# A change to a kernel

A Trainium2 kernel in raw Bass. Each change is traced through the code before it is run; then its result is given, and at the end why.

## The inputs

The reference program's inputs, by name, type and shape:

~~~text
x: float32 [32, 128, 128]
cond_1024: float32 [32, 128]
fside_Bx1x1024x16_0: float32 [32, 1, 128, 16]
itok_B_14_1018: int32 [32]
L0_cond_W_f: float32 [128, 128]
L0_cond_b_f: float32 [128]
L0_cond_W_i: float32 [128, 128]
L0_cond_b_i: float32 [128]
L0_cond_W_h: float32 [128, 128]
L0_cond_b_h: float32 [128]
L1_cond_W_router: float32 [8, 256]
L1_cond_router_bias: float32 [8]
L1_cond_s_w1: float32 [2, 256, 128]
L1_cond_s_w3: float32 [2, 256, 128]
L1_cond_s_w2: float32 [2, 128, 256]
L1_cond_r_w1: float32 [8, 128, 128]
L1_cond_r_w2: float32 [8, 128, 128]
L2_cond_W: float32 [128, 128]
L2_cond_fc_bias: float32 [128]
~~~

## The kernel

This version passes the check below. Parts that the changes do not touch are left out, as marked.

~~~python
import concourse.bass as bass
from concourse import mybir
from contextlib import ExitStack
B, S, D = 32, 128, 128
R = 16
E = 8
SHARED = 2
GB = 4
N = GB * S
GROUPS = B // GB
PAD = S + 1
EPS = 1e-8
KEEP = 0.8
BIG = 3.0e38
SU = SHARED * 2
NH = 6
HALF = N // 2
KEPT = 128
MIDDLE = (2, 3, 4, 5)
NM = len(MIDDLE)
APART = 4
WF, WI, WH = 0, 1, 2
W1, W3, WR = 0, SU, 2 * SU
UPS = 2 * SU + E
X_CHUNKS = ((0, 1), (1, 2), (2, 3), (3, GROUPS))
TILE = 32
COND, BIASES, ROUTER = 0, B, B + 4
ROUTE_BIAS = ROUTER + 2 * TILE
INDEX = ROUTE_BIAS + E
RANK = INDEX + 2
SMALL = RANK + E
GATE_STEPS = 23
SETUP_STEPS = 8
def build(nc, xT, small_in, vT, uD, itok, gatesT, s1T, s3T, s2T, r1T, r2T, wlT, outT):
    F32, F32R, I32 = mybir.dt.float32, mybir.dt.float32r, mybir.dt.int32
    ALU, ACT, AX = mybir.AluOpType, mybir.ActivationFunctionType, mybir.AxisListType
    gate_dram = nc.dram_tensor("gate_dram", [GROUPS, TILE, N], F32, kind="Internal").ap()
    with ExitStack() as ctx:
        def sb(name, shape, dt=F32):
            return ctx.enter_context(nc.sbuf_tensor(name, shape, dt))
        def sem(name):
            return ctx.enter_context(nc.semaphore(name))
        w_gate = sb("w_gate", [128, 3, 128])
        w_raw = sb("w_raw", [128, UPS, 128])
        w_hi = sb("w_hi", [128, UPS, 128], F32R)
        w_lo = sb("w_lo", [128, UPS, 128], F32R)
        w_down = sb("w_down", [128, SU + E, 128])
        w_gate_hi = sb("w_gate_hi", [128, 3, 128], F32R)
        w_gate_lo = sb("w_gate_lo", [128, 3, 128], F32R)
        x_hi = sb("x_hi", [128, N], F32R)
        x_lo = sb("x_lo", [128, N], F32R)
        down_hi = sb("down_hi", [128, NM, 128], F32R)
        down_lo = sb("down_lo", [128, NM, 128], F32R)
        w_lin = sb("w_lin", [128, 2 * S])
        small = sb("small", [128, SMALL])
        router = small[:, ROUTER:ROUTER + 2 * TILE].rearrange("p (h e) -> p h e", h=2)
        cond = small[:, COND:COND + B]
        biases = small[:, BIASES:BIASES + 4]
        route_bias = small[:, ROUTE_BIAS:ROUTE_BIAS + E]
        rank = small[:, RANK:RANK + E]
        index = small[:, INDEX:INDEX + 2]
        eps_col = sb("eps_col", [128, 1])
        ones = sb("ones", [128, 128])
        scan_mask = sb("scan_mask", [128, GB * PAD])
        tok_i = sb("tok_i", [128, B], I32)
        tok_f = sb("tok_f", [128, B])
        keep = sb("keep", [128, B])
        all_zero = sb("all_zero", [128, B])
        hit_a = sb("hit_a", [128, B])
        hit_b = sb("hit_b", [128, B])
        gain = sb("gain", [128, B])
        bias2 = sb("bias2", [128, B])
        route_cond = sb("route_cond", [128, GROUPS])
# ... lines 74 to 108 left out
        silu = [sb(f"silu{p}", [128, N]) for p in range(2)]
        h_shared = sb("h_shared", [128, SU, N])
        h_gated = [sb(f"h_gated{p}", [128, N]) for p in range(NH)]
        gated_hi = [sb(f"gated_hi{p}", [128, N], F32R) for p in range(NM)]
# ... lines 113 to 120 left out
        two_banks = ctx.enter_context(nc.psum_tensor("two_banks", [128, 2, N], F32))
        bank = [two_banks[:, 0, :]] + [ctx.enter_context(nc.psum_tensor(f"bank{i}", [128, N], F32)) for i in range(1, 7)]
        ACC, ROUTE, LINEAR = bank[5], bank[6], two_banks[:, 1, :]
        ROWS, PAIR = 2 * R, 2 * S
        PAIRS = ((bank[1], bank[2]), (bank[3], bank[4]), (bank[0], bank[1]), (bank[2], bank[3]))
        GATE_BANKS = (bank[4], bank[0], bank[1])
        FIRST_GATES = ((bank[4], bank[0], bank[3]), (bank[1], bank[2], ACC))
        SECOND_GATES = (bank[0], LINEAR, ACC)
        def gate_banks(g):
            return SECOND_GATES if g == 1 else GATE_BANKS
        UP = (bank[2], bank[3], bank[4], bank[0], bank[1], bank[2], bank[3], bank[4])
        LAST = (LINEAR, bank[6], bank[0], bank[1])
# ... lines 133 to 142 left out
        pool_ready, pads_ready, padding_ready = sem("pool_ready"), sem("pads_ready"), sem("padding_ready")
        keep_ready = sem("keep_ready")
        setup_step, cond_routed, route_cond_ready = sem("setup_step"), sem("cond_routed"), sem("route_cond_ready")
        shared_split, routed_split = sem("shared_split"), sem("routed_split")
        gate_weight_split, x_hi_ready, x_lo_ready = sem("gate_weight_split"), sem("x_hi_ready"), sem("x_lo_ready")
        gates_mm = sem("gates_mm")
# ... lines 149 to 174 left out
        def side(h):
            return slice(h * HALF, (h + 1) * HALF)
        def padded(h):
            return slice(h * 2 * PAD, (h + 1) * 2 * PAD)
        def pair_of(t, h):
            return t[:].rearrange("p (b s) -> p b s", b=GB)[:, 2 * h:2 * h + 2]
        def part(h, first, second):
            return (first, second)[h]
        def cols(g):
            return slice(g * N, (g + 1) * N)
        def seq(t):
            return t[:].rearrange("p (b s) -> p b s", b=GB)
        def backwards(t):
            return t[:, ::-1]
        @block.sync
        def _(sp):
            def load_x(c):
                a, b = X_CHUNKS[c]
                sp.dma_start(x_all[:, a * N:b * N], xT[:, a * N:b * N]).then_inc(x_loaded[c], 16)
            def load_lowrank(g):
                if g >= 2:
                    sp.wait_ge(lowrank_mm, 2 * g - 2)
                sp.dma_start(v_in[g % 2][:], vT[:, g * D:(g + 1) * D]).then_inc(v_loaded[g % 2], 16)
                sp.dma_start(u_in[g % 2][:], uD[:, cols(g)]).then_inc(u_loaded[g % 2], 16)
# ... lines 199 to 208 left out
            def store(g):
                sp.wait_ge(out_ready, g + 1)
                sp.dma_start(outT[:, cols(g)], out_sb[:]).then_inc(out_stored, 16)
# ... lines 212 to 214 left out
            sp.dma_start(w_lin[:], wlT).then_inc(consts_loaded, 16)
            sp.dma_start(w_raw[:, W1:W3, :], s1T).then_inc(s1_loaded, 16)
            sp.dma_start(w_raw[:, W3:WR, :], s3T).then_inc(s3_loaded, 16)
            sp.dma_start(w_raw[:, WR:UPS, :], r1T).then_inc(r1_loaded, 16)
            sp.dma_start(w_down[:, 0:SU], s2T).then_inc(down_loaded, 16)
            sp.dma_start(w_down[:, SU:], r2T).then_inc(down_loaded, 16)
            load_x(2)
            load_lowrank(1)
# ... lines 223 to 238 left out
        def _(act):
            def load_table(name):
                nc.scalar.preload_act_table_set(name)
            def first_sigmoids(h):
                act.wait_ge(part(h, half_gates, gates_mm), 1)
                nc.scalar.activation(forget[0][:, side(h)], FIRST_GATES[h][0][:, 0:HALF], ACT.Sigmoid, bias=biases[:, 0:1])\
                    .then_inc(part(h, half_forget, forget_ready), 1)
                act.wait_ge(part(h, half_gates, gates_mm), 2)
                nc.scalar.activation(inp[:, side(h)], FIRST_GATES[h][1][:, 0:HALF], ACT.Sigmoid, bias=biases[:, 1:2])\
                    .then_inc(part(h, half_inp, inp_ready), 1)
            def sigmoids(g):
                act.wait_ge(gates_mm, 3 * g + 1)
                if g >= 2:
                    act.wait_ge(forget_norm_ready, g - 1)
                nc.scalar.activation(forget[g % 2][:], gate_banks(g)[0][:], ACT.Sigmoid, bias=biases[:, 0:1])\
                    .then_inc(forget_ready, 1)
                act.wait_ge(gates_mm, 3 * g + 2)
                act.wait_ge(inp_cand_ready, g)
                nc.scalar.activation(inp[:], gate_banks(g)[1][:], ACT.Sigmoid, bias=biases[:, 1:2]).then_inc(inp_ready, 1)
            def first_logs(h):
                act.wait_ge(part(h, half_sum, gate_sum_ready), 1)
                nc.scalar.activation(log_sum[:, side(h)], gate_sum[:, side(h)], ACT.Ln, bias=eps_col[:, 0:1])\
                    .then_inc(part(h, half_log, log_sum_ready), 1)
            def first_inverses(h):
                act.wait_ge(part(h, half_log, log_sum_ready), 1)
                nc.scalar.activation(inv_sum[:, side(h)], log_sum[:, side(h)], ACT.Exp, scale=-1.0)\
                    .then_inc(part(h, half_inv, inv_sum_ready), 1)
            def inverses(g):
                act.wait_ge(gate_sum_ready, g + 1)
                nc.scalar.activation(log_sum[:], gate_sum[:], ACT.Ln, bias=eps_col[:, 0:1]).then_inc(log_sum_ready, 1)
                act.wait_ge(log_sum_ready, g + 1)
                if g >= 1:
                    act.wait_ge(new_info_ready, g)
                nc.scalar.activation(inv_sum[:], log_sum[:], ACT.Exp, scale=-1.0).then_inc(inv_sum_ready, 1)
            def first_retentions(h):
                act.wait_ge(part(h, half_norm, forget_norm_ready), 1)
                nc.scalar.activation(pair_of(log_ret, h)[:, :, 1:PAD], pair_of(forget_norm, h), ACT.Ln, bias=eps_col[:, 0:1])\
                    .then_inc(part(h, half_ret, log_ret_ready), 1)
            def first_scalings(h):
                act.wait_ge(part(h, half_cum, log_cum_ready), 1)
                for j in range(2 * h, 2 * h + 2):
                    last = nc.scalar.activation(scaling[:, j * S:(j + 1) * S], log_cum[:, j * PAD:j * PAD + S], ACT.Exp,
                                                scale=-1.0, bias=log_cum[:, j * PAD + S:(j + 1) * PAD])
                last.then_inc(part(h, half_scaling, scaling_ready), 1)
                nc.scalar.activation(pair_of(retained, h), pair_of(log_cum, h)[:, :, 1:PAD], ACT.Exp)\
                    .then_inc(part(h, half_retained, retained_ready), 1)
            def scores(g):
                act.wait_ge(route_mm, g + 1)
                if g == 0:
                    act.wait_ge(route_cond_ready, 1)
                else:
                    act.wait_ge(score_ready, g)
                nc.scalar.activation(score_rows[:], ROUTE[:, 0:S], ACT.Sigmoid, bias=route_cond[:, g:g + 1])\
                    .then_inc(score_rows_ready, 1)
            def split_x1(g):
                act.wait_ge(x1_ready, g + 1)
                nc.scalar.activation(x1_hi[g % 2][:], x1[g % 2][:], ACT.Copy).then_inc(x1_hi_ready, 1)
            def silus(g):
                for s in range(SU):
                    k = SU * g + s
                    act.wait_ge(shared_mm, k + 1)
                    if k >= 2:
                        act.wait_ge(h_shared_ready, k - 1)
                    nc.scalar.activation(silu[s % 2][:], PAIRS[s][0][:], ACT.Silu).then_inc(silu_ready, 1)
                    if s == 1 and g >= 2:
                        output(g - 2)
                    if s == 1 and g == 0:
                        split_x1(0)
                    if s == 2 and g == 0:
                        act.wait_ge(r1_loaded, 16)
                        nc.scalar.activation(w_hi[:, WR:UPS, :], w_raw[:, WR:UPS, :], ACT.Copy).then_inc(routed_split, 1)
            def gelu(g, e):
                act.wait_ge(expert_mm, E * g + e + 1)
                nc.scalar.activation(UP[e][:], UP[e][:], ACT.Gelu).then_inc(gelu_ready, 1)
            def x_high(g):
                act.wait_ge(x_loaded[len(X_CHUNKS) - 1], 16)
                if g > APART:
                    act.wait_ge(gates_mm, 3 * g)
                nc.scalar.activation(x_hi[:], x_all[:, cols(g)], ACT.Copy).then_inc(x_hi_ready, 1)
            def gated_high(g, i):
                k = E * g + MIDDLE[i]
                act.wait_ge(h_gated_ready, k + 1)
                if g >= 2:
                    act.wait_ge(down_mm, k - E + 1)
                nc.scalar.activation(gated_hi[i][:], h_gated[k % NH][:], ACT.Copy).then_inc(gated_hi_ready, 1)
            def linear(g):
                act.wait_ge(linear_mm, g + 1)
                if g == 0:
                    act.wait_ge(setup_step, SETUP_STEPS)
                for j in range(GB):
                    last = nc.scalar.activation(LINEAR[:, j * S:(j + 1) * S], LINEAR[:, j * S:(j + 1) * S], ACT.Gelu,
                                                bias=bias2[:, GB * g + j:GB * g + j + 1])
                last.then_inc(act2_ready, 1)
            def output(g):
                act.wait_ge(x3_ready, g + 1)
                if g >= 1:
                    act.wait_ge(out_stored, 16 * g)
                for j in range(GB):
                    last = nc.scalar.activation(out_sb[:, j * S:(j + 1) * S], x3[:, j * S:(j + 1) * S], ACT.Copy,
                                                scale=gain[:, GB * g + j:GB * g + j + 1])
                last.then_inc(out_ready, 1)
            load_table("sigmoid_and_others")
            act.dma_start(w_gate[:], gatesT).then_inc(wg_loaded, 16)
            act.dma_start(small[:], small_in).then_inc(small_loaded, 16)
            act.dma_start(tok_i[:], itok.partition_broadcast(128)).then_inc(tok_loaded, 16)
            act.wait_ge(small_loaded, 16)
            act.wait_ge(pads_ready, 4)
            first_sigmoids(0)
            first_sigmoids(1)
            load_table("natural_log_exp_and_others")
            first_logs(0)
            first_logs(1)
            first_inverses(0)
            first_inverses(1)
            first_retentions(0)
            first_retentions(1)
            first_scalings(0)
            first_scalings(1)
            load_table("sigmoid_and_others")
            sigmoids(1)
            scores(0)
            for g in range(GROUPS):
                nxt = g + 1 < GROUPS
                if g >= 1 and nxt:
                    load_table("natural_log_exp_and_others")
                    inverses(g + 1)
                load_table("silu_and_others")
                silus(g)
                if g == 0:
                    load_table("natural_log_exp_and_others")
                    inverses(1)
                if g + 2 < GROUPS:
                    load_table("sigmoid_and_others")
                    sigmoids(g + 2)
                load_table("gelu_and_others")
                if APART <= g + 3 < GROUPS:
                    x_high(g + 3)
                for e in range(E):
                    gelu(g, e)
                    if e == 1 and g >= 1:
                        linear(g - 1)
                    if e - 1 in MIDDLE and g >= 1:
                        gated_high(g, MIDDLE.index(e - 1))
                    if e == 5 and g == 0:
                        act.wait_ge(down_loaded, 32)
                        nc.scalar.activation(down_hi[:], w_down[:, SU + MIDDLE[0]:SU + MIDDLE[0] + NM], ACT.Copy)\
                            .then_inc(down_split, 1)
                    if e == 2 and g == 1:
                        nc.scalar.activation(w_gate_hi[:], w_gate[:], ACT.Copy).then_inc(gate_weight_split, 1)
                    if e == 2 and g >= 1 and nxt:
                        split_x1(g + 1)
                    if e == 4 and g == 0:
                        act.wait_ge(s1_loaded, 16)
                        act.wait_ge(s3_loaded, 16)
                        nc.scalar.activation(w_hi[:, W1:WR, :], w_raw[:, W1:WR, :], ACT.Copy).then_inc(shared_split, 1)
                if g == 0:
                    split_x1(1)
                if nxt:
                    load_table("sigmoid_and_others")
                    scores(g + 1)
            output(GROUPS - 2)
            for j in range(GB):
                act.wait_ge(last_linear_mm, j + 1)
                column = GB * (GROUPS - 1) + j
                nc.scalar.activation(LAST[j][:, 0:S], LAST[j][:, 0:S], ACT.Gelu, bias=bias2[:, column:column + 1])\
                    .then_inc(last_act2_ready, 1)
        @block.gpsimd
        def _(pool):
            nc.gpsimd.memset(ones[:], 1.0).then_inc(pool_ready, 1)
            nc.gpsimd.memset(gate_cols[:], 0.0).then_inc(padding_ready, 1)
            def new_infos(g):
                pool.wait_ge(inv_sum_ready, g + 1)
                pool.wait_ge(inp_cand_ready, g + 1)
                if g == 1:
                    pool.wait_ge(suffix_ready, 1)
                else:
                    pool.wait_ge(gate_step, GATE_STEPS * (g - 1) + 9)
                nc.gpsimd.tensor_tensor(new_info[:], inp_cand[:], inv_sum[:], ALU.mult).then_inc(new_info_ready, 1)
            def scale(g):
                pool.wait_ge(suffix_ready, g)
                pool.wait_ge(new_info_ready, g + 1)
                pool.wait_ge(scaled_cum_ready, g)
                nc.gpsimd.tensor_tensor(seq(scaled)[:, :, 1:PAD], seq(suffix)[:, :, 1:PAD], seq(new_info), ALU.mult)\
                    .then_inc(scaled_ready, 1)
            def add_x(g):
                pool.wait_ge(decay_ready, g)
                if g >= 2:
                    pool.wait_ge(x1_ready, g)
                    pool.wait_ge(scaled_cum_ready, g + 1)
                nc.gpsimd.tensor_tensor(seq(x_decay), seq(decay)[:, :, 1:PAD], seq(x_all[:, cols(g)]), ALU.add)\
                    .then_inc(x_decay_ready, 1)
            def split_x1(g):
                pool.wait_ge(x1_hi_ready, g + 1)
                nc.gpsimd.tensor_tensor(x1_lo[g % 2][:], x1[g % 2][:], x1_hi[g % 2][:].bitcast(F32), ALU.subtract)\
                    .then_inc(x1_lo_ready, 1)
            def gate_total(g):
                pool.wait_ge(forget_ready, g + 1)
                pool.wait_ge(inp_ready, g + 1)
                pool.wait_ge(log_sum_ready, g)
                nc.gpsimd.tensor_tensor(gate_sum[:], forget[g % 2][:], inp[:], ALU.add).then_inc(gate_sum_ready, 1)
            def first_low(g):
                k = E * g + MIDDLE[0]
                pool.wait_ge(gated_hi_ready, NM * (g - 1) + 1)
                if g >= 2:
                    pool.wait_ge(down_mm, k - E + 1)
                nc.gpsimd.tensor_tensor(gated_lo[0][:], h_gated[k % NH][:], gated_hi[0][:].bitcast(F32), ALU.subtract)\
                    .then_inc(first_lo_ready, 1)
            pool.wait_ge(x1_ready, 1)
# ... lines 447 to 458 left out
        def _(dve):
            tt = nc.vector.tensor_tensor
            def normalize(g):
                dve.wait_ge(inv_sum_ready, g + 1)
                tt(forget_norm[:], forget[g % 2][:], inv_sum[:], ALU.mult).then_inc(forget_norm_ready, 1)
                dve.wait_ge(forget_norm_ready, g + 1)
                nc.vector.tensor_scalar(seq(rate)[:, :, 1:PAD], seq(forget_norm), EPS, None, ALU.add).then_inc(rate_ready, 1)
            def suffix_product(g):
                dve.wait_ge(rate_ready, g)
                dve.wait_ge(scaled_ready, g)
                nc.vector.tensor_tensor_scan(backwards(suffix), backwards(rate), backwards(pad_one), 1.0, ALU.mult, ALU.add)\
                    .then_inc(suffix_ready, 1)
            def decay_product(g):
                nc.vector.tensor_copy(seq(carry)[:, :, 0:1], cond[:, GB * g:GB * (g + 1)].unsqueeze(2)).then_inc(carry_ready, 1)
                dve.wait_ge(carry_ready, g)
                dve.wait_ge(x_decay_ready, g - 1)
                nc.vector.tensor_tensor_scan(decay[:], rate[:], carry[:], 0.0, ALU.mult, ALU.add).then_inc(decay_ready, 1)
            def first_total(h):
                dve.wait_ge(part(h, half_forget, forget_ready), 1)
                dve.wait_ge(part(h, half_inp, inp_ready), 1)
                tt(gate_sum[:, side(h)], forget[0][:, side(h)], inp[:, side(h)], ALU.add)\
                    .then_inc(part(h, half_sum, gate_sum_ready), 1)
            def first_candidates(h):
                dve.wait_ge(part(h, half_gates, gates_mm), 3)
                nc.vector.scalar_tensor_tensor(inp_cand[:, side(h)], FIRST_GATES[h][2][:, 0:HALF], biases[:, 2:3],
                                               inp[:, side(h)], ALU.add, ALU.mult)\
                    .then_inc(part(h, half_cand, inp_cand_ready), 1)
            def first_normalize(h):
                dve.wait_ge(part(h, half_inv, inv_sum_ready), 1)
                tt(forget_norm[:, side(h)], forget[0][:, side(h)], inv_sum[:, side(h)], ALU.mult)\
                    .then_inc(part(h, half_norm, forget_norm_ready), 1)
            def first_news(h):
                dve.wait_ge(part(h, half_cand, inp_cand_ready), 1)
                tt(new_info[:, side(h)], inp_cand[:, side(h)], inv_sum[:, side(h)], ALU.mult)\
                    .then_inc(part(h, half_new, new_info_ready), 1)
            def first_retention(h):
                dve.wait_ge(part(h, half_ret, log_ret_ready), 1)
                nc.vector.tensor_tensor_scan(log_cum[:, padded(h)], scan_mask[:, padded(h)], log_ret[:, padded(h)], 0.0,
                                             ALU.mult, ALU.add).then_inc(part(h, half_cum, log_cum_ready), 1)
            def first_scale(h):
                dve.wait_ge(part(h, half_scaling, scaling_ready), 1)
                dve.wait_ge(part(h, half_new, new_info_ready), 1)
                tt(pair_of(scaled, h)[:, :, 1:PAD], pair_of(scaling, h), pair_of(new_info, h), ALU.mult)\
                    .then_inc(part(h, half_scaled, scaled_ready), 1)
            def first_scaled_sum(h):
                dve.wait_ge(part(h, half_scaled, scaled_ready), 1)
                nc.vector.tensor_tensor_scan(scaled_cum[:, padded(h)], scan_mask[:, padded(h)], scaled[:, padded(h)], 0.0,
                                             ALU.mult, ALU.add).then_inc(part(h, half_scaled_cum, scaled_cum_ready), 1)
            def first_hidden_state(h):
                dve.wait_ge(part(h, half_scaled_cum, scaled_cum_ready), 1)
                dve.wait_ge(part(h, half_retained, retained_ready), 1)
                for j in range(2 * h, 2 * h + 2):
                    last = nc.vector.scalar_tensor_tensor(
                        hidden[:, j * S:(j + 1) * S], retained[:, j * S:(j + 1) * S], cond[:, j:j + 1],
                        scaled_cum[:, j * PAD + 1:(j + 1) * PAD], ALU.mult, ALU.add)
                last.then_inc(part(h, half_hidden, hidden_ready), 1)
            def first_residual1(h):
                dve.wait_ge(part(h, half_hidden, hidden_ready), 1)
                tt(x1[0][:, side(h)], hidden[:, side(h)], x_all[:, side(h)], ALU.add).then_inc(part(h, half_x1, x1_ready), 1)
            def scaled_sum(g):
                dve.wait_ge(scaled_ready, g + 1)
                nc.vector.tensor_tensor_scan(scaled_cum[:], scan_mask[:], scaled[:], 0.0, ALU.mult, ALU.add)\
                    .then_inc(scaled_cum_ready, 1)
            def residual1(g):
                dve.wait_ge(scaled_cum_ready, g + 1)
                dve.wait_ge(x_decay_ready, g)
                tt(seq(x1[g % 2]), seq(scaled_cum)[:, :, 1:PAD], seq(x_decay), ALU.add).then_inc(x1_ready, 1)
            def candidates(g):
                dve.wait_ge(gates_mm, 3 * g + 3)
                dve.wait_ge(inp_ready, g + 1)
                dve.wait_ge(new_info_ready, g)
                nc.vector.scalar_tensor_tensor(inp_cand[:], gate_banks(g)[2][:], biases[:, 2:3], inp[:], ALU.add, ALU.mult)\
                    .then_inc(inp_cand_ready, 1)
            def turn_scores(g):
                dve.wait_ge(score_rows_ready, g + 1)
                if g >= 1:
                    dve.wait_ge(gates_T_ready, g)
                nc.vector.transpose(score[:], score_rows[:]).then_inc(score_ready, 1)
            sc = score[:].rearrange("p (k c) -> p k c", c=TILE)[:, :, 0:E]
            gate_out = gate_cols[:].rearrange("p (k c) -> p k c", c=TILE)[:, :, 0:E]
            def wide(t):
                return t[:].unsqueeze(2).to_broadcast([128, GB, E])
            def per_expert(t):
                return t.unsqueeze(1).to_broadcast([128, GB, E])
            def gate_link(g, done):
                def link(ins, wait=True):
                    nonlocal done
                    ins.then_inc(gate_step, 1)
                    done += 1
                    if wait:
                        dve.wait_ge(gate_step, GATE_STEPS * g + done)
                return link
            def mark_top(link, a, src):
                link(nc.vector.tensor_reduce(t1["max" + a][:], t8[src][:], AX.X, ALU.max))
                link(tt(t8["top" + a][:], t8[src][:], wide(t1["max" + a]), ALU.is_equal))
            def mark_first(link, a):
                link(tt(t8["ranked" + a][:], t8["top" + a][:], per_expert(rank), ALU.mult))
                link(nc.vector.tensor_reduce(t1["first" + a][:], t8["ranked" + a][:], AX.X, ALU.max))
                link(tt(t8["one" + a][:], t8["ranked" + a][:], wide(t1["first" + a]), ALU.is_equal))
            def top_first(g):
                link = gate_link(g, 0)
                dve.wait_ge(score_ready, g + 1)
                link(tt(t8["biased"][:], sc, per_expert(route_bias), ALU.add))
                mark_top(link, "1", "biased")
            def one_first(g):
                mark_first(gate_link(g, 3), "1")
            def top_second(g):
                link = gate_link(g, 6)
                link(nc.vector.scalar_tensor_tensor(t8["rest"][:], t8["one1"][:], -BIG, t8["biased"][:],
                                                    ALU.mult, ALU.add))
                mark_top(link, "2", "rest")
            def one_second(g):
                mark_first(gate_link(g, 9), "2")
            def chosen_sum(g):
                link = gate_link(g, 12)
                link(tt(t8["chosen"][:], t8["one1"][:], t8["one2"][:], ALU.add))
                link(tt(t8["kept"][:], t8["chosen"][:], sc, ALU.mult))
                link(nc.vector.tensor_reduce(t1["denom"][:], t8["kept"][:], AX.X, ALU.add))
            def chosen_inverse(g):
                link = gate_link(g, 15)
                link(nc.vector.tensor_scalar(t1["denom_eps"][:], t1["denom"][:], 1e-9, None, ALU.add), wait=False)
                link(nc.vector.tensor_scalar(t1["valid"][:], t1["denom"][:], 1e-9, None, ALU.is_gt))
                link(nc.vector.reciprocal(t1["inv_denom"][:], t1["denom_eps"][:]), wait=False)
                link(nc.vector.tensor_scalar(t1["fallback"][:], t1["valid"][:], -0.5, 0.5, ALU.mult, ALU.add))
            def chosen_gates(g):
                link = gate_link(g, 19)
                if g == 0:
                    dve.wait_ge(padding_ready, 1)
                link(tt(t1["gain_valid"][:], t1["inv_denom"][:], t1["valid"][:], ALU.mult), wait=False)
                link(tt(t8["even"][:], t8["chosen"][:], wide(t1["fallback"]), ALU.mult))
                link(tt(t8["gate_a"][:], t8["kept"][:], wide(t1["gain_valid"]), ALU.mult))
                link(tt(gate_out, t8["gate_a"][:], t8["even"][:], ALU.add), wait=False)
            def gates_out(g):
                dve.wait_ge(gate_step, GATE_STEPS * (g + 1))
                if g >= 1:
                    dve.wait_ge(gate_stored, 16 * g)
                nc.vector.transpose(gate_T[:], gate_cols[:]).then_inc(gates_T_ready, 1)
            def shared(g, s):
                k = SU * g + s
                dve.wait_ge(silu_ready, k + 1)
                nc.vector.scalar_tensor_tensor(h_shared[:, s, :], silu[s % 2][:], 1.0 / SHARED, PAIRS[s][1][:],
                                               ALU.mult, ALU.mult).then_inc(h_shared_ready, 1)
            def expert(g, e):
                k = E * g + e
                dve.wait_ge(gelu_ready, k + 1)
                if e % 2 == 0:
                    dve.wait_ge(gates_loaded[g % 2][e // 2], 16 * (g // 2 + 1))
                if k >= NH:
                    dve.wait_ge(down_mm, k - NH + 1)
                tt(h_gated[k % NH][:], UP[e][:], gates[g % 2][:, e * N:(e + 1) * N], ALU.mult).then_inc(h_gated_ready, 1)
            def x_low(g):
                if g == APART:
                    dve.wait_ge(gate_weight_split, 1)
                    tt(w_gate_lo[:], w_gate[:], w_gate_hi[:].bitcast(F32), ALU.subtract).then_inc(gate_weight_split, 1)
                dve.wait_ge(x_hi_ready, g - APART + 1)
                if g > APART:
                    dve.wait_ge(gates_mm, 3 * g)
                tt(x_lo[:], x_all[:, cols(g)], x_hi[:].bitcast(F32), ALU.subtract).then_inc(x_lo_ready, 1)
            def gated_low(g, i):
                k = E * g + MIDDLE[i]
                dve.wait_ge(gated_hi_ready, NM * (g - 1) + i + 1)
                if g >= 2:
                    dve.wait_ge(down_mm, k - E + 1)
                tt(gated_lo[i][:], h_gated[k % NH][:], gated_hi[i][:].bitcast(F32), ALU.subtract).then_inc(gated_lo_ready, 1)
            def residual2(g):
                dve.wait_ge(down_mm, E * (g + 1))
                if g >= 1:
                    dve.wait_ge(linear_mm, g)
                nc.vector.scalar_tensor_tensor(x2[:], ACC[:], 1.0 / 4, x1[g % 2][:], ALU.mult, ALU.add)\
                    .then_inc(x2_ready, 1)
            def effective(g):
                dve.wait_ge(lowrank_mm, 2 * g + 2)
                if g == 0:
                    dve.wait_ge(consts_loaded, 16)
                if g >= 2:
                    dve.wait_ge(linear_mm, g - 1)
                nc.vector.scalar_tensor_tensor(w_eff[g % 2][:].rearrange("p (h c) -> p h c", h=2), two_banks[:, :, 0:PAIR],
                                               1.0 / (D * R), w_lin[:].unsqueeze(1).to_broadcast([128, 2, PAIR]),
                                               ALU.mult, ALU.add).then_inc(w_eff_ready, 1)
            def residual3(g):
                dve.wait_ge(act2_ready, g + 1)
                dve.wait_ge(x2_ready, g + 1)
                if g >= 1:
                    dve.wait_ge(out_ready, g)
                tt(x3[:], LINEAR[:], x2[:], ALU.add).then_inc(x3_ready, 1)
            setup = [0]
            def link(ins):
                setup[0] += 1
                ins.then_inc(setup_step, 1)
                dve.wait_ge(setup_step, setup[0])
            nc.vector.memset(eps_col[:], EPS).then_inc(pads_ready, 1)
            nc.vector.memset(seq(log_ret)[:, :, 0:1], 0.0).then_inc(pads_ready, 1)
            nc.vector.memset(seq(scaled)[:, :, 0:1], 0.0).then_inc(pads_ready, 1)
            link(nc.vector.memset(scan_mask[:], 1.0))
            nc.vector.memset(seq(scan_mask)[:, :, 0:1], 0.0).then_inc(pads_ready, 1)
            nc.vector.memset(seq(rate)[:, :, 0:1], 0.0).then_inc(pads_ready, 1)
            nc.vector.memset(carry[:], 0.0).then_inc(pads_ready, 1)
            nc.vector.memset(pad_one[:], 0.0).then_inc(pads_ready, 1)
            dve.wait_ge(pads_ready, 7)
            nc.vector.memset(seq(pad_one)[:, :, 0:1], 1.0).then_inc(pads_ready, 1)
            dve.wait_ge(pads_ready, 8)
            dve.wait_ge(small_loaded, 16)
            nc.vector.tensor_scalar(keep[:], cond, KEEP, None, ALU.is_lt).then_inc(keep_ready, 1)
            link(nc.vector.tensor_scalar(bias2[:], cond, biases[:, 3:4], None, ALU.add))
            dve.wait_ge(tok_loaded, 16)
            link(nc.vector.tensor_copy(tok_f[:], tok_i[:]))
            nc.vector.tensor_scalar(hit_a[:], tok_f[:], index[:, 0:1], None, ALU.is_equal)
            link(nc.vector.tensor_scalar(hit_b[:], tok_f[:], index[:, 1:2], None, ALU.is_equal))
            link(tt(hit_a[:], hit_a[:], hit_b[:], ALU.add))
            first_total(0)
            first_total(1)
            first_candidates(0)
            first_candidates(1)
            dve.wait_ge(cond_routed, 1)
            link(nc.vector.tensor_scalar(all_zero[:], ROUTE[:, KEPT:KEPT + B], 0.0, None, ALU.is_equal))
            nc.vector.tensor_copy(route_cond[:], ROUTE[:, KEPT + B:KEPT + B + GROUPS]).then_inc(route_cond_ready, 1)
            effective(0)
            first_normalize(0)
            first_normalize(1)
            first_news(0)
            first_retention(0)
            first_news(1)
            first_retention(1)
            first_scale(0)
            first_scaled_sum(0)
            first_scale(1)
            first_hidden_state(0)
            first_residual1(0)
            first_scaled_sum(1)
            first_hidden_state(1)
            first_residual1(1)
            candidates(1)
            def first_x1_low():
                dve.wait_ge(x1_hi_ready, 1)
                tt(x1_lo[0][:], x1[0][:], x1_hi[0][:].bitcast(F32), ALU.subtract).then_inc(x1_lo_ready, 1)
            def shared_low():
                dve.wait_ge(shared_split, 1)
                tt(w_lo[:, W1:WR, :], w_raw[:, W1:WR, :], w_hi[:, W1:WR, :].bitcast(F32), ALU.subtract)\
                    .then_inc(shared_split, 1)
            def routed_low():
                dve.wait_ge(routed_split, 1)
                tt(w_lo[:, WR:UPS, :], w_raw[:, WR:UPS, :], w_hi[:, WR:UPS, :].bitcast(F32), ALU.subtract)\
                    .then_inc(routed_split, 1)
            def down_low():
                dve.wait_ge(down_split, 1)
                tt(down_lo[:], w_down[:, SU + MIDDLE[0]:SU + MIDDLE[0] + NM], down_hi[:].bitcast(F32), ALU.subtract)\
                    .then_inc(down_split, 1)
            def mask_gain():
                link(tt(hit_b[:], all_zero[:], hit_a[:], ALU.mult))
                link(tt(gain[:], hit_b[:], keep[:], ALU.max))
                nc.vector.tensor_scalar(gain[:], gain[:], 1.0, None, ALU.add).then_inc(keep_ready, 1)
                dve.wait_ge(keep_ready, 2)
                assert setup[0] == SETUP_STEPS, setup
            def first_step():
                turn_scores(0)
                top_first(0)
                one_first(0)
                top_second(0)
                shared(0, 0)
                one_second(0)
                shared(0, 1)
                chosen_sum(0)
                chosen_inverse(0)
                chosen_gates(0)
                shared(0, 2)
                gates_out(0)
                first_x1_low()
                shared(0, 3)
                routed_low()
                normalize(1)
                suffix_product(1)
                candidates(2)
                expert(0, 0)
                expert(0, 1)
                decay_product(1)
                expert(0, 2)
                expert(0, 3)
                scaled_sum(1)
                expert(0, 4)
                residual1(1)
                expert(0, 5)
                expert(0, 6)
                expert(0, 7)
                shared_low()
            def start(g):
                nxt = g + 1 < GROUPS
                if APART <= g + 2 < GROUPS:
                    x_low(g + 2)
                turn_scores(g)
                top_first(g)
                one_first(g)
                effective(g)
                top_second(g)
                residual2(g - 1)
                shared(g, 0)
                one_second(g)
                chosen_sum(g)
                shared(g, 1)
                chosen_inverse(g)
                chosen_gates(g)
                gates_out(g)
                if nxt:
                    normalize(g + 1)
                shared(g, 2)
                if nxt:
                    suffix_product(g + 1)
                shared(g, 3)
                if g == 1:
                    down_low()
                    mask_gain()
            def experts(g):
                nxt = g + 1 < GROUPS
                if g + 2 < GROUPS:
                    candidates(g + 2)
                if nxt:
                    decay_product(g + 1)
                    scaled_sum(g + 1)
                expert(g, 0)
                expert(g, 1)
                if nxt:
                    residual1(g + 1)
                expert(g, 2)
                expert(g, 3)
                residual3(g - 1)
                expert(g, 4)
                expert(g, 5)
                gated_low(g, 1)
                expert(g, 6)
                gated_low(g, 2)
                gated_low(g, 3)
                expert(g, 7)
            first_step()
            for g in range(1, GROUPS):
                start(g)
                experts(g)
            last = GROUPS - 1
            dve.wait_ge(down_mm, E * GROUPS)
            dve.wait_ge(linear_mm, last)
            for h in range(2):
                half = slice(h * HALF, (h + 1) * HALF)
                nc.vector.scalar_tensor_tensor(x2[:, half], ACC[:, half], 1.0 / 4, x1[last % 2][:, half], ALU.mult, ALU.add)\
                    .then_inc(last_x2_ready, 1)
            for j in range(GB):
                dve.wait_ge(last_x2_ready, j // 2 + 1)
                nc.vector.tensor_scalar(x2_gain[:, j * S:(j + 1) * S], x2[:, j * S:(j + 1) * S],
                                        gain[:, GB * last + j:GB * last + j + 1], None, ALU.mult).then_inc(x2_gain_ready, 1)
            dve.wait_ge(out_ready, last)
            for j in range(GB):
                dve.wait_ge(last_act2_ready, j + 1)
                dve.wait_ge(x2_gain_ready, j + 1)
                done = nc.vector.scalar_tensor_tensor(x3[:, j * S:(j + 1) * S], LAST[j][:, 0:S],
                                                      gain[:, GB * last + j:GB * last + j + 1],
                                                      x2_gain[:, j * S:(j + 1) * S], ALU.mult, ALU.add)
                if j % 2:
                    done.then_inc(last_out_ready, 1)
        @block.tensor
        def _(pe):
            def split_product(out, w, g):
                hi, lo = x1_hi[g % 2][:], x1_lo[g % 2][:]
                nc.tensor.matmul(out, w_hi[:, w, :], hi, start=True, stop=False)
                nc.tensor.matmul(out, w_lo[:, w, :], hi, start=False, stop=False)
                return nc.tensor.matmul(out, w_hi[:, w, :], lo, start=False, stop=True)
            def keep_clock(n):
                for _ in range(n):
                    nc.tensor.matmul(ROUTE[:, 0:128], ones[:], ones[:], start=True, stop=True)
            def gate_waits(g, n):
                if g == 1:
                    pe.wait_ge((w_eff_ready, w_eff_ready, inp_cand_ready)[n], 1)
                elif g >= 2 and n == 0:
                    pe.wait_ge(h_shared_ready, SU * (g - 2) + 2)
                elif g >= 2 and n == 1:
                    pe.wait_ge(silu_ready, SU * (g - 2) + 3)
                elif g >= 2:
                    pe.wait_ge(h_shared_ready, SU * (g - 2) + 3)
            def first_gates(h, n):
                nc.tensor.matmul(FIRST_GATES[h][n][:, 0:HALF], w_gate[:, n, :], x_all[:, side(h)], start=True, stop=True)\
                    .then_inc(part(h, half_gates, gates_mm), 1)
            def gates_pre(g):
# ... lines 837 to 839 left out
                for n in (WF, WI, WH):
                    gate_waits(g, n)
                    if g < APART:
                        last = nc.tensor.matmul(gate_banks(g)[n][:], w_gate[:, n, :], x_all[:, cols(g)], start=True, stop=True)
                    else:
                        if n == WF:
                            pe.wait_ge(gate_weight_split, 2)
                            pe.wait_ge(x_lo_ready, g - APART + 1)
                        nc.tensor.matmul(gate_banks(g)[n][:], w_gate_hi[:, n, :], x_hi[:], start=True, stop=False)
                        nc.tensor.matmul(gate_banks(g)[n][:], w_gate_lo[:, n, :], x_hi[:], start=False, stop=False)
                        last = nc.tensor.matmul(gate_banks(g)[n][:], w_gate_hi[:, n, :], x_lo[:], start=False, stop=True)
                    last.then_inc(gates_mm, 1)
            def lowrank(g):
                pe.wait_ge(v_loaded[g % 2], 16 * (g // 2 + 1))
                pe.wait_ge(u_loaded[g % 2], 16 * (g // 2 + 1))
                if g == 0:
                    pe.wait_ge(half_inp, 1)
                else:
                    pe.wait_ge(h_gated_ready, E * (g - 1) + 4)
                if g >= 2:
                    pe.wait_ge(x3_ready, g - 1)
                for h in range(2):
                    rows = slice(h * ROWS, (h + 1) * ROWS)
                    nc.tensor.matmul(two_banks[:, h, 0:PAIR], v_in[g % 2][rows, :], u_in[g % 2][rows, h * PAIR:(h + 1) * PAIR],
                                     start=True, stop=True, tile_position=(h * ROWS, 0)).then_inc(lowrank_mm, 1)
            def whole_product(out, w, columns):
                return nc.tensor.matmul(out, w_raw[:, w, :], x1[0][:, columns], start=True, stop=True)
            def first_shared_half(h, s):
                if s == 0:
                    pe.wait_ge(part(h, half_x1, x1_ready), 1)
                if h == 0 and s == 0:
                    pe.wait_ge(s1_loaded, 16)
                    pe.wait_ge(s3_loaded, 16)
                    pe.wait_ge(forget_ready, 1)
                    pe.wait_ge(inp_ready, 1)
                if h == 0 and s == 1:
                    pe.wait_ge(half_cand, 1)
                    pe.wait_ge(half_forget, 1)
                whole_product(PAIRS[s][0][:, side(h)], W1 + s, side(h))
                last = whole_product(PAIRS[s][1][:, side(h)], W3 + s, side(h))
                if h == 1:
                    last.then_inc(shared_mm, 1)
            def first_shared(s):
                pe.wait_ge(*((forget_ready, 2) if s == 2 else (h_shared_ready, 1)))
                whole_product(PAIRS[s][0][:], W1 + s, slice(0, N))
                pe.wait_ge(silu_ready, s - 1)
                whole_product(PAIRS[s][1][:], W3 + s, slice(0, N)).then_inc(shared_mm, 1)
            def shared_up(g, s):
                if g == 1 and s == 0:
                    pe.wait_ge(shared_split, 2)
                if s == 0:
                    pe.wait_ge(x1_lo_ready, g + 1)
                if s == 0:
                    pe.wait_ge(h_gated_ready, E * (g - 1) + 5)
                elif s == 1:
                    pe.wait_ge(h_gated_ready, E * (g - 1) + 7)
                elif s == 2:
                    pe.wait_ge(w_eff_ready, g + 1)
                else:
                    pe.wait_ge(h_shared_ready, SU * g + 1)
                split_product(PAIRS[s][0][:], W1 + s, g)
                if s == 0:
                    pe.wait_ge(h_gated_ready, E * (g - 1) + 6)
                elif s == 1:
                    pe.wait_ge(h_gated_ready, E * (g - 1) + 8)
                elif s == 2:
                    pe.wait_ge(silu_ready, SU * g + 1)
                else:
                    pe.wait_ge(silu_ready, SU * g + 2)
                split_product(PAIRS[s][1][:], W3 + s, g).then_inc(shared_mm, 1)
            def shared_down(g, s):
                if g == 0 and s == 0:
                    pe.wait_ge(down_loaded, 32)
                    pe.wait_ge(inp_cand_ready, 2)
                if g >= 1 and s == 0:
                    pe.wait_ge(x2_ready, g)
                pe.wait_ge(h_shared_ready, SU * g + s + 1)
                nc.tensor.matmul(ACC[:], w_down[:, s, :], h_shared[:, s, :], start=(s == 0), stop=False)
            def route(g):
                pe.wait_ge(x1_ready, g + 1)
                if g >= 1:
                    pe.wait_ge(score_rows_ready, g)
                for j in range(GB):
                    last = nc.tensor.matmul(ROUTE[j * TILE:(j + 1) * TILE, 0:S], router[:, 0, :], x1[g % 2][:, j * S:(j + 1) * S],
                                            start=True, stop=True, tile_position=(0, j * TILE))
                last.then_inc(route_mm, 1)
            def up(g, e):
                if g == 0 and e == 0:
                    pe.wait_ge(routed_split, 2)
                    pe.wait_ge(x1_lo_ready, 1)
                last_group = g + 2 >= GROUPS
                if e == 0:
                    pe.wait_ge(silu_ready, SU * g + 4)
                elif e == 1:
                    pe.wait_ge(h_shared_ready, SU * g + 4)
                elif e == 2:
                    pe.wait_ge(*((h_shared_ready, SU * g + 2) if last_group else (forget_ready, g + 3)))
                elif e == 3:
                    pe.wait_ge(*((silu_ready, SU * g + 3) if last_group else (inp_ready, g + 3)))
                elif e == 4:
                    pe.wait_ge(*((h_shared_ready, SU * g + 3) if last_group else (inp_cand_ready, g + 3)))
                else:
                    pe.wait_ge(h_gated_ready, E * g + e - 4)
                split_product(UP[e][:], WR + e, g).then_inc(expert_mm, 1)
            def expert_down(g, e):
                k = E * g + e
                if g >= 1 and e in MIDDLE:
                    i = MIDDLE.index(e)
                    pe.wait_ge(down_split, 2)
# ... lines 949 to 958 left out
                pe.wait_ge(h_gated_ready, k + 1)
                nc.tensor.matmul(ACC[:], w_down[:, SU + e, :], h_gated[k % NH][:], start=False, stop=(e == E - 1))\
                    .then_inc(down_mm, 1)
            def linear(g):
                pe.wait_ge(x2_ready, g + 1)
                pe.wait_ge(w_eff_ready, g + 1)
                if g >= 1:
                    pe.wait_ge(x3_ready, g)
                for j in range(GB):
                    last = nc.tensor.matmul(LINEAR[:, j * S:(j + 1) * S], w_eff[g % 2][:, j * S:(j + 1) * S],
                                            x2[:, j * S:(j + 1) * S], start=True, stop=True)
                last.then_inc(linear_mm, 1)
            def step(g):
# ... lines 972 to 988 left out
                for e in range(E):
                    if e == 5 and g == 0:
                        route(1)
                    if e == 6 and g == 0:
                        lowrank(1)
                        shared_up(1, 0)
                    if e == 2 and g >= 1:
                        up(g, 7)
                        if nxt:
# ... lines 998 to 1012 left out
            first_gates(1, WH)
            pe.wait_ge(keep_ready, 1)
            nc.tensor.matmul(ROUTE[:, KEPT:KEPT + B], ones[:], keep[:], start=True, stop=True)
            for j in range(GB):
# ... lines 1017 to 1042 left out
_OUT = (D, B * S)
def kernel(x, cond_1024, fside_Bx1x1024x16_0, itok_B_14_1018, L0_cond_W_f, L0_cond_b_f, L0_cond_W_i, L0_cond_b_i,
# ... lines 1045 to 1049 left out
    def lay(a, *axes):
        a = np.asarray(a)
        return np.ascontiguousarray(a.transpose(*axes) if axes else a)
# ... lines 1053 to 1062 left out
    arrays = {
# ... lines 1064 to 1074 left out
        "gatesT": lay(np.stack([np.asarray(a) for a in (L0_cond_W_f, L0_cond_W_i, L0_cond_W_h)]), 2, 0, 1),
        "s1T": lay(s_w1.reshape(SU, 128, D), 2, 0, 1),
        "s3T": lay(s_w3.reshape(SU, 128, D), 2, 0, 1),
        "s2T": lay(s_w2.reshape(SHARED, D, 2, 128), 3, 0, 2, 1).reshape(128, SU, D),
        "r1T": lay(L1_cond_r_w1, 2, 0, 1),
        "r2T": lay(L1_cond_r_w2, 2, 0, 1),
# ... lines 1081 to 1083 left out
    args = [nc.dram_tensor(f"in_{n}", a.shape, mybir.dt.from_np(a.dtype), kind="ExternalInput").ap()
            for n, a in arrays.items()]
    out = nc.dram_tensor("out_T", _OUT, mybir.dt.float32, kind="ExternalOutput").ap()
# ... lines 1087 to 1091 left out
~~~

## The check

Each version is built for the chip and then run in the instruction-level simulator with its race detector on. The run must end, and the outputs must be finite and agree with the reference within bounds. A version can fail by a data race, a semaphore race, a deadlock, NaN or inf, wrong values, a read of memory that it has not written, or a refusal by the build. The simulator fills memory that was never written with NaN and refuses most reads of bytes that still belong to an earlier tile.

## Change 1, to the kernel above

~~~diff
--- before.py
+++ after.py
@@ -18,7 +18,7 @@
 KEPT = 128
 MIDDLE = (2, 3, 4, 5)
 NM = len(MIDDLE)
-APART = 4
+APART = 3
 WF, WI, WH = 0, 1, 2
 W1, W3, WR = 0, SU, 2 * SU
 UPS = 2 * SU + E
@@ -31,6 +31,7 @@
 SMALL = RANK + E
 GATE_STEPS = 23
 SETUP_STEPS = 8
+BIAS_STEP = 2
 def build(nc, xT, small_in, vT, uD, itok, gatesT, s1T, s3T, s2T, r1T, r2T, wlT, outT):
     F32, F32R, I32 = mybir.dt.float32, mybir.dt.float32r, mybir.dt.int32
     ALU, ACT, AX = mybir.AluOpType, mybir.ActivationFunctionType, mybir.AxisListType
@@ -324,13 +325,15 @@
             def linear(g):
                 act.wait_ge(linear_mm, g + 1)
                 if g == 0:
-                    act.wait_ge(setup_step, SETUP_STEPS)
+                    act.wait_ge(setup_step, BIAS_STEP)
                 for j in range(GB):
                     last = nc.scalar.activation(LINEAR[:, j * S:(j + 1) * S], LINEAR[:, j * S:(j + 1) * S], ACT.Gelu,
                                                 bias=bias2[:, GB * g + j:GB * g + j + 1])
                 last.then_inc(act2_ready, 1)
             def output(g):
                 act.wait_ge(x3_ready, g + 1)
+                if g == 0:
+                    act.wait_ge(keep_ready, 2)
                 if g >= 1:
                     act.wait_ge(out_stored, 16 * g)
                 for j in range(GB):
@@ -383,7 +386,7 @@
                         act.wait_ge(down_loaded, 32)
                         nc.scalar.activation(down_hi[:], w_down[:, SU + MIDDLE[0]:SU + MIDDLE[0] + NM], ACT.Copy)\
                             .then_inc(down_split, 1)
-                    if e == 2 and g == 1:
+                    if e == 7 and g == 0:
                         nc.scalar.activation(w_gate_hi[:], w_gate[:], ACT.Copy).then_inc(gate_weight_split, 1)
                     if e == 2 and g >= 1 and nxt:
                         split_x1(g + 1)
@@ -660,6 +663,7 @@
             dve.wait_ge(small_loaded, 16)
             nc.vector.tensor_scalar(keep[:], cond, KEEP, None, ALU.is_lt).then_inc(keep_ready, 1)
             link(nc.vector.tensor_scalar(bias2[:], cond, biases[:, 3:4], None, ALU.add))
+            assert setup[0] == BIAS_STEP, setup
             dve.wait_ge(tok_loaded, 16)
             link(nc.vector.tensor_copy(tok_f[:], tok_i[:]))
             nc.vector.tensor_scalar(hit_a[:], tok_f[:], index[:, 0:1], None, ALU.is_equal)
@@ -691,10 +695,11 @@
             def first_x1_low():
                 dve.wait_ge(x1_hi_ready, 1)
                 tt(x1_lo[0][:], x1[0][:], x1_hi[0][:].bitcast(F32), ALU.subtract).then_inc(x1_lo_ready, 1)
-            def shared_low():
+            def shared_low(first, past):
                 dve.wait_ge(shared_split, 1)
-                tt(w_lo[:, W1:WR, :], w_raw[:, W1:WR, :], w_hi[:, W1:WR, :].bitcast(F32), ALU.subtract)\
-                    .then_inc(shared_split, 1)
+                pairs = [t[:, W1:WR, :].rearrange("p (h s) c -> p h s c", h=2)[:, :, first:past, :]
+                         for t in (w_lo, w_raw, w_hi)]
+                tt(pairs[0], pairs[1], pairs[2].bitcast(F32), ALU.subtract).then_inc(shared_split, 1)
             def routed_low():
                 dve.wait_ge(routed_split, 1)
                 tt(w_lo[:, WR:UPS, :], w_raw[:, WR:UPS, :], w_hi[:, WR:UPS, :].bitcast(F32), ALU.subtract)\
@@ -739,10 +744,11 @@
                 expert(0, 5)
                 expert(0, 6)
                 expert(0, 7)
-                shared_low()
+                shared_low(0, 1)
+                shared_low(1, SU)
             def start(g):
                 nxt = g + 1 < GROUPS
-                if APART <= g + 2 < GROUPS:
+                if APART < g + 2 < GROUPS:
                     x_low(g + 2)
                 turn_scores(g)
                 top_first(g)
@@ -757,15 +763,14 @@
                 chosen_inverse(g)
                 chosen_gates(g)
                 gates_out(g)
+                if g + 2 == APART:
+                    x_low(APART)
                 if nxt:
                     normalize(g + 1)
                 shared(g, 2)
                 if nxt:
                     suffix_product(g + 1)
                 shared(g, 3)
-                if g == 1:
-                    down_low()
-                    mask_gain()
             def experts(g):
                 nxt = g + 1 < GROUPS
                 if g + 2 < GROUPS:
@@ -779,6 +784,8 @@
                     residual1(g + 1)
                 expert(g, 2)
                 expert(g, 3)
+                if g == 1:
+                    down_low()
                 residual3(g - 1)
                 expert(g, 4)
                 expert(g, 5)
@@ -787,6 +794,8 @@
                 gated_low(g, 2)
                 gated_low(g, 3)
                 expert(g, 7)
+                if g == 1:
+                    mask_gain()
             first_step()
             for g in range(1, GROUPS):
                 start(g)
@@ -885,8 +894,8 @@
                 pe.wait_ge(silu_ready, s - 1)
                 whole_product(PAIRS[s][1][:], W3 + s, slice(0, N)).then_inc(shared_mm, 1)
             def shared_up(g, s):
-                if g == 1 and s == 0:
-                    pe.wait_ge(shared_split, 2)
+                if g == 1 and s < 2:
+                    pe.wait_ge(shared_split, 2 + s)
                 if s == 0:
                     pe.wait_ge(x1_lo_ready, g + 1)
                 if s == 0:
~~~

### Trace

1. Hunks in order.
 - `APART` 4→3: the first group whose gates use the split product `w_gate_hi/lo`, `x_hi/lo`.
 - `BIAS_STEP = 2`, used by `linear(0)`.
 - `output(0)` gains `wait_ge(keep_ready, 2)`.
 - ACT's `w_gate_hi` copy moves from group 1, e=2 to group 0, e=7.
 - An assert follows the `bias2` link.
 - `shared_low` takes a range and runs twice, so `shared_split` ends at 3.
 - `start` calls `x_low(g+2)` at the top only for g+2 > 3, and calls `x_low(3)` after `gates_out(1)`.
 - `down_low` moves after `expert(1,3)`; `mask_gain` moves after `expert(1,7)`.
 - PE's `shared_up(1,s)` waits for 2+s when s<2.

2. Counts of `setup_step`. `link(memset(scan_mask))` gives 1 and `link(... bias2 ...)` gives 2, so the new assert holds. Then tok_f 3, hit_b 4, hit_a 5, all_zero 6, and in `mask_gain` hit_b 7 and gain 8, so `assert setup[0] == SETUP_STEPS` holds at the new place. Every link waits for its own increment on DVE, so ACT's `wait_ge(setup_step, 2)` is met only by the `bias2` write or later. `linear(0)` reads only `bias2`. Closed.

3. Does `output` see a finished `gain`? The old wait for 8 sat in `linear(0)`, and `residual3(0)` now comes before `mask_gain`, so `x3_ready` no longer covers `gain`. The new wait does: `keep_ready` gets 1 from `keep` and 2 from the final `tensor_scalar(gain, ...)`, both on DVE, the first one far earlier. `output(0)` is the first ACT reader, in `silus(2)` at s=1; later outputs follow it on ACT. The DVE readers in the tail come after `dve.wait_ge(keep_ready, 2)`.

4. Could that wait deadlock? ACT stands in `silus(2)`, and DVE must end `experts(1)`. That needs `gelu(1,7)`, `act2_ready` 1 from `linear(0)`, `gated_hi_ready` 4 and `inp_ready` 4 from `sigmoids(3)`, all issued by ACT in step 1 or before. `residual1(2)` needs `inverses(2)`, in step 1. Nothing needs ACT beyond `silus(2)`. No cycle.

5. Split of group 3, ACT side. GROUPS is 8. At g=0, `APART <= 3` holds, so `x_high(3)` runs with no `gates_mm` wait: it is the first writer of `x_hi`. It waits `x_loaded[3]`, whose chunk (3, 8) holds group 3. The load's place on SP is left out; the printed waits show no dependence of it on a gelu of group 0. `x_hi_ready` becomes 1. At g=1, `x_high(4)` waits `gates_mm` 12, which is `gates_pre(3)` complete; at g=4, `x_high(7)` waits 21.

6. DVE side. `x_low(3)` waits `gate_weight_split` 1 (ACT, group 0 e=7), writes `w_gate_lo`, raises it to 2, waits `x_hi_ready` 3-3+1 = 1, writes `x_lo`, raises `x_lo_ready` to 1. The guard `g + 2 == APART` fires once, at g=1. `start(2)` calls `x_low(4)`: `x_hi_ready` 2 and `gates_mm` 12. `start(5)` calls `x_low(7)`: `x_hi_ready` 5, `gates_mm` 21. No group is missed or doubled. `w_gate` bytes reached ACT's copy through earlier gate sigmoids, which depend on PE matmuls from `w_gate`; DVE comes after ACT by the semaphore.

7. PE side. `gates_pre(3)` now waits `gate_weight_split` 2 and `x_lo_ready` 1. Is there a cycle with DVE, which does `gates_out(1)` first? PE's WF already waits `h_shared_ready` 4·1+2 = 6, i.e. `shared(1,1)`. WI waits `silu_ready` 7 and WH `h_shared_ready` 7, so the `shared_up(1,2)` products must be issued before `gates_pre(3)`. Between `shared(1,1)` and `x_low(3)` DVE does only the gate chain and `gates_out(1)`, whose `gate_stored` 16 belongs to group 0. None of it needs group 3's gates. `shared(1,2)`, which WH needs, follows `x_low(3)` after `normalize(2)`; `inverses(2)` is issued by ACT before `silus(1)`. No cycle.

8. Overwrites of `x_hi` and `x_lo`. `x_high(4)` overwrites what PE and `x_low(3)` read. `gates_mm` 12 implies all three products ended, and these waited on `x_lo_ready` 1, so both readers are past. ACT reaching that wait already passed `sigmoids(3)`, which needs `gates_mm` 11, so only WH remains and it needs only `shared(1,2)`. Closed.

9. `shared_low`. `W1:WR` is 8 rows, viewed as h=2, s=4. (0,1) covers rows 0 and 4; (1,4) covers 1-3 and 5-7. All 8 rows are written. Free shape is [2,1,128] then [2,3,128], at most three free dims, unit innermost step, SBUF fp32 from partition 0; the 128-element rows merge with s. The Trainium skill's VectorE state page names three 3-D patterns for the tensor_tensor layout, which suits this. Output dtype and bitcast are unchanged.

10. `shared_split`: ACT makes 1; DVE waits 1, makes 2, then 3. PE `shared_up(1,0)` waits 2 and reads rows 0 and W3+0 = 4, the first piece; `shared_up(1,1)` waits 3 and later s follow on PE. Could the second DVE write race with PE's read? Row 4 lies inside the span 1..7 of the second write but not in its elements, because the h step is 4 rows and each run holds three. Disjoint bytes. DVE increments are in order on one FIFO, so 2 means the first piece is complete.

11. `down_low` after `expert(1,3)`. PE's `expert_down(1,2)` waits `down_split` 2. Does `expert(1,0..3)` need a PE instruction after that wait? `up(1,7)` is issued at e==2 after waiting `h_gated_ready` 8+3 = 11; ups 0-6 feed gelus in ACT order. `expert(1,3)` needs `up(1,3)`, the gates load, and `down_mm` 11-6+1 = 6, which is group 0's. ACT's `linear(0)` wait sits before `gelu(1,2)`, and `up(1,7)`, issued before `expert_down(1,2)`, waits `h_gated_ready` 11 anyway, so PE's `linear(0)` is ahead of it. The full order in `step` is left out; the printed lines show no cycle.

12. Moved `w_gate_hi` after `gelu(0,7)`: ACT-only, no earlier reader. `mask_gain` inputs `all_zero`, `hit_a`, `keep` are finished in setup and not rewritten.

13. Numbers: group 3 uses the same three-term product already used for groups 4-7, so similar error is expected. The riskiest new access is PE's read of `w_lo` row 4 beside DVE's second piece, closed by disjoint rows and `shared_split` 2+s. The next is `gain` in `output(0)`, closed by `keep_ready` 2. No fault was found; the forecast is a pass, with the hidden order of `step` and the SP loads as the remaining doubt.

Verdict before the run: it passes the check (chance of passing: 86 in 100).

### Result

The version passed the check.

## Why change 1 passed

A near version deadlocked:

~~~text
DeadlockException: Deadlock detected!
simulate(): machine quiescent with 25 timeline(s) still parked — deadlock:
  core 0 I-1194: parked on SemWait { wait: SyncWait { sync_type: semaphore, id: 171, ant_name: Some("gelu_ready"), wait_mode: sem_ge_imm, wait_value: Some(11), wait_reg: None }, receive_overhead_ns: 11 }
  core 0 I-2248: parked on SemWait { wait: SyncWait { sync_type: semaphore, id: 172, ant_name: Some("h_gated_ready"), wait_mode: sem_ge_imm, wait_value: Some(11), wait_reg: None }, receive_overhead_ns: 29 }
[cut]
~~~

From that version to this one:

~~~diff
--- before.py
+++ after.py
@@ -32,4 +32,5 @@
 GATE_STEPS = 23
 SETUP_STEPS = 8
+BIAS_STEP = 2
 def build(nc, xT, small_in, vT, uD, itok, gatesT, s1T, s3T, s2T, r1T, r2T, wlT, outT):
     F32, F32R, I32 = mybir.dt.float32, mybir.dt.float32r, mybir.dt.int32
@@ -325,5 +326,5 @@
                 act.wait_ge(linear_mm, g + 1)
                 if g == 0:
-                    act.wait_ge(setup_step, SETUP_STEPS)
+                    act.wait_ge(setup_step, BIAS_STEP)
                 for j in range(GB):
                     last = nc.scalar.activation(LINEAR[:, j * S:(j + 1) * S], LINEAR[:, j * S:(j + 1) * S], ACT.Gelu,
@@ -332,4 +333,6 @@
             def output(g):
                 act.wait_ge(x3_ready, g + 1)
+                if g == 0:
+                    act.wait_ge(keep_ready, 2)
                 if g >= 1:
                     act.wait_ge(out_stored, 16 * g)
@@ -661,4 +664,5 @@
             nc.vector.tensor_scalar(keep[:], cond, KEEP, None, ALU.is_lt).then_inc(keep_ready, 1)
             link(nc.vector.tensor_scalar(bias2[:], cond, biases[:, 3:4], None, ALU.add))
+            assert setup[0] == BIAS_STEP, setup
             dve.wait_ge(tok_loaded, 16)
             link(nc.vector.tensor_copy(tok_f[:], tok_i[:]))
~~~

The version could most easily have broken at ACT's `linear(0)`. ACT reaches it in group 1 after `gelu(1,1)`. The change moves `mask_gain`, which makes the last two `setup_step` increments (7 and 8), behind `expert(1,7)`.

The near version kept `act.wait_ge(setup_step, SETUP_STEPS)`, that is 8. There `gelu_ready` stops at 8+2 = 10, while `expert(1,2)` waits for 8+2+1 = 11: the parked `gelu_ready` wait of the message. `h_gated_ready` then stops at 10. The parked wait for 11 is likely PE's, in `up(1,7)` (8+7-4). DVE never reaches `mask_gain`, so 8 never comes.

`act.wait_ge(setup_step, BIAS_STEP)` breaks that cycle. `linear` needs only `bias2`, whose link makes step 2. In the kernel before the change, `mask_gain` stood in `start(1)`, ahead of `experts(1)`, so 8 was reached in time.

With `mask_gain` behind `residual3(0)`, `x3_ready` no longer covers `gain`; `act.wait_ge(keep_ready, 2)` in `output(0)` does. The deciding rule is in the code: ACT and DVE each follow program order, and a wait must not need an increment that stands behind its own result. The message shows the two parked values.

On a chip. No chip run of this version is shown, and a pass in the simulator leaves that open.

The trace in hindsight. The forecast was right. Steps 2 to 4 decided it: 2 recounts `setup_step` and finds `bias2` finished at 2; 4 finds that DVE needs `act2_ready` 1 from `linear(0)` before it can end `experts(1)`, where `mask_gain` now stands; 3 gives `gain` to `keep_ready` 2.

Step 13 ranked PE's read of `w_lo` beside the second piece as riskiest; the near run shows the `linear(0)` wait could stop the kernel.

Steps 7 and 11 rested on the left-out order in `step` ("PE's `linear(0)` is ahead of it"), and step 5 on the left-out place of a load. The pass settles these doubts for the simulator, and step 13's doubt about group 3's accuracy within the check's bounds.

To carry over. When a producer that makes the last counts of a shared semaphore is moved later, look for every wait on its full count that stands ahead of work the producer's own queue needs. If such a wait is lowered, check which other reads it had covered.
